# A change to a kernel

A Trainium2 kernel in raw Bass. Each change is traced through the code before it is run; then its result is given, and at the end why.

## The inputs

From the reference program:

~~~python
kernel_name = 'mk_dlrm_tower_d1_rec_r8_f79c23'
~~~

The reference program's inputs, by name, type and shape:

~~~text
r_dense_features: float32 [2048, 128]
ids: int32 [2048, 26]
tbl_0: float32 [1000, 128]
tbl_1: float32 [12500, 128]
tbl_2: float32 [1000, 128]
tbl_3: float32 [125000, 128]
tbl_4: float32 [1250, 128]
tbl_5: float32 [1000, 128]
tbl_6: float32 [12500, 128]
tbl_7: float32 [12500, 128]
tbl_8: float32 [1000, 128]
tbl_9: float32 [1250, 128]
tbl_10: float32 [1250, 128]
tbl_11: float32 [1000, 128]
tbl_12: float32 [1000, 128]
tbl_13: float32 [1250, 128]
tbl_14: float32 [12500, 128]
tbl_15: float32 [1000, 128]
tbl_16: float32 [12500, 128]
tbl_17: float32 [1000, 128]
tbl_18: float32 [12500, 128]
tbl_19: float32 [12500, 128]
tbl_20: float32 [1000, 128]
tbl_21: float32 [1000, 128]
tbl_22: float32 [1250, 128]
tbl_23: float32 [1000, 128]
tbl_24: float32 [1250, 128]
tbl_25: float32 [1000, 128]
W_top1: float32 [607, 512]
b_top1: float32 [512]
W_top2: float32 [512, 256]
b_top2: float32 [256]
W_top3: float32 [256, 1]
~~~

## The kernel

This version passes the check below.

~~~python
import numpy as np
import concourse.bass as bass
from concourse import mybir
from contextlib import ExitStack
BATCH, DIM, TABLES = 2048, 128, 26
VOCAB = [1000, 12500, 1000, 125000, 1250, 1000, 12500, 12500, 1000, 1250, 1250, 1000, 1000, 1250,
         12500, 1000, 12500, 1000, 12500, 12500, 1000, 1000, 1250, 1000, 1250, 1000]
FEATURES = TABLES + 1
PAIRS = FEATURES * (FEATURES - 1) // 2
HIDDEN1, HIDDEN2 = 512, 256
BLOCK_LOOKUPS = [10, 10, 10, 10, 9, 9, 9, 9]
LOOKUPS, FEWEST = max(BLOCK_LOOKUPS), min(BLOCK_LOOKUPS)
LOOKED_UP = [t for t in range(TABLES) if VOCAB[t] == 1000][:LOOKUPS]
ORDER = [t + 1 for t in LOOKED_UP] + [t + 1 for t in range(TABLES) if t not in LOOKED_UP] + [0]
GATHERED = [f - 1 for f in ORDER[FEWEST:-1]]
SIDE = FEATURES - 1
BAND = 5
BLOCK = 256
def pair_list():
    pairs = []
    for r0 in range(0, SIDE - 1, BAND):
        pairs += [(r, s) for r in range(r0, r0 + BAND) for s in range(r0 + BAND - 1, SIDE)]
    pairs.append((SIDE - 1, SIDE - 1))
    for i in range(BAND - 1):
        pairs += [(r0 + i, s) for r0 in range(0, SIDE - 1, BAND) for s in range(r0 + i, r0 + BAND - 1)]
    return pairs
def pair_rows():
    rows = []
    for r, s in pair_list():
        a, b = sorted((ORDER[r], ORDER[s + 1]))
        rows.append(DIM + a * FEATURES - a * (a + 1) // 2 + (b - a - 1))
    assert len(set(rows)) == PAIRS
    return rows
def dlrm_tower(nc, dense, ids_gathered, ids_looked_up, tables, w1_dense, w1_pairs, b1, w2, b2, w3, out):
    fp32, fp32r = mybir.dt.float32, mybir.dt.float32r
    i32, i16, u32 = mybir.dt.int32, mybir.dt.int16, mybir.dt.uint32
    ALU, ACT = mybir.AluOpType, mybir.ActivationFunctionType
    TILE = 128
    TILES = BATCH // TILE
    BLOCKS = BATCH // BLOCK
    UNITS = [(t, 2) for t in range(0, TILES - 2, 2)] + [(TILES - 2, 1), (TILES - 1, 1)]
    UNIT_OF = {t + i: u for u, (t, n) in enumerate(UNITS) for i in range(n)}
    def grouped(features):
        n = -(-len(features) // 4)
        return [features[len(features) * e // n:len(features) * (e + 1) // n] for e in range(n)]
    GROUP = [grouped(list(range(BLOCK_LOOKUPS[t * TILE // BLOCK], FEATURES))) for t in range(TILES)]
    GROUP_USES = [(t, e) for t in range(TILES) for e in range(len(GROUP[t]))]
    GROUP_NO = {use: n for n, use in enumerate(GROUP_USES)}
    ROW_SLOTS = 9
    CHUNKS = 8
    HALF = 16
    KCH = [128, 128, PAIRS - 256, DIM]
    N1, N2 = HIDDEN1 // 128, HIDDEN2 // 128
    HOTS = 8
    RAW, LIDS = 6, 4
    LOOKS = [(b, i) for b in range(BLOCKS) for i in range(BLOCK_LOOKUPS[b])]
    timed = []
    def at(time, *step):
        timed.append((time, len(timed), step))
    def look_time(k, h):
        b, i = LOOKS[k]
        return b - 1 + (i + h / 2) / BLOCK_LOOKUPS[b] + (0.02 if b else 0.0)
    def embed_time(t, e):
        return ((-0.35, 0.15, 0.65, 1.05, 1.6, 2.05)[t] if t < 6 else t / 2 - 0.6) + 0.24 * e / len(GROUP[t])
    for i in range(LOOKUPS):
        at(-1.6 + 0.1 * i if i >= RAW else -2.0 + i / 100, "load", i)
        at((-1.5, -1.3)[i] if i < 2 else -1.1 + 0.1 * i, "split", i)
    at(-0.55, "weights_load")
    for k in range(len(LOOKS)):
        at(look_time(k - LIDS, 1) + 0.002 if k >= LIDS else -1.995 + k / 100, "lids", k)
        for h in range(2):
            at(look_time(k - 1, h) + 0.001 if k >= 1 else -1.4 + h / 50, "hots", k, h)
            at(look_time(k, h), "look", k, h)
    for t in range(TILES):
        for e in range(len(GROUP[t])):
            at(embed_time(t, e), "embed", t, e)
        before = GROUP_NO[t, len(GROUP[t]) - 1] - ROW_SLOTS
        at(embed_time(*GROUP_USES[before]) + 0.001 if before >= 0 else -1.9, "drow", t)
        for n in (2 * t, 2 * t + 1):
            at(t // 2 + 0.03 + 0.33 * (t % 2) + 0.13 * (n % 2), "gram", n)
        at(t // 2 + 0.25 + 0.33 * (t % 2), "pairs", t)
    for j in range(6):
        at(0.2 + 0.06 * j, "weights", j)
    for u, (t, count) in enumerate(UNITS):
        begin = t // 2 + (0.67 if count == 2 else 0.46 + 0.3 * (t % 2))
        for c in range(2):
            at(begin + 0.02 * c, "z", u, c)
        for n in range(N1):
            at(begin + 0.08 + 0.08 * n, "l1", u, n)
        for n in range(N2):
            at(begin + 0.42 + 0.07 * n, "l2", u, n)
        at(begin + 0.59, "l3", u)
    STEPS = [step for _, _, step in sorted(timed)]
    def pair_of_looks(k):
        first = k - LOOKS[k][1] % 2
        return first, min(first + 1, k - LOOKS[k][1] + len([1 for b, _ in LOOKS if b == LOOKS[k][0]]) - 1)
    emb_bank_of, emb_before = {}, {}
    last_step = [None] * 3
    through = [-3, -2, -1]
    for now, s in enumerate(STEPS):
        if s[0] == "embed" or (s[0] == "look" and s[2] == 0 and pair_of_looks(s[1])[0] == s[1]):
            i = through.index(min(through))
            assert through[i] < now
            emb_bank_of[s], emb_before[s] = i, last_step[i]
            last_step[i] = s if s[0] == "embed" else ("look", pair_of_looks(s[1])[1], 1)
            through[i] = STEPS.index(last_step[i])
    mlp_uses = [s for s in STEPS if s[0] in ("z", "l1", "l2", "l3")]
    mlp_use = {s: i for i, s in enumerate(mlp_uses)}
    placed = {s: i + 1 for i, s in enumerate(s for s in STEPS if s[0] == "embed" or (
        s[0] == "look" and s[2] == 1 and pair_of_looks(s[1])[1] == s[1]))}
    over_raw = [s for s in placed if s[1] >= (BLOCK_LOOKUPS[0] if s[0] == "look" else 2)][0]
    ctx = ExitStack()
    with ctx:
        def sb(name, shape, dt=fp32):
            return ctx.enter_context(nc.sbuf_tensor(name, shape, dt))
        def sem(name):
            return ctx.enter_context(nc.semaphore(name))
        def banks(name, n):
            return [ctx.enter_context(nc.psum_tensor(f"{name}{i}", [128, 512], fp32)) for i in range(n)]
        ident = sb("ident", [128, 128])
        emb_at = nc.sbuf_base
        emb = sb("emb", [128, 2 * BLOCK, FEATURES])
        raw = nc.alloc_sbuf_tensor_at("raw", [128, RAW, CHUNKS * DIM], fp32, offset=emb_at + BLOCK * FEATURES * 4)
        room_at = nc.sbuf_base
        room = sb("room", [128, 2 * (N1 + 3) * BLOCK])
        h1h = nc.alloc_sbuf_tensor_at("h1h", [128, N1, BLOCK], fp32r, offset=room_at)
        h1l = nc.alloc_sbuf_tensor_at("h1l", [128, N1, BLOCK], fp32r, offset=room_at + N1 * BLOCK * 4)
        zh_at = room_at + 2 * N1 * BLOCK * 4
        zh = nc.alloc_sbuf_tensor_at("zh", [128, 3, BLOCK], fp32r, offset=zh_at)
        zl = nc.alloc_sbuf_tensor_at("zl", [128, 3, BLOCK], fp32r, offset=zh_at + 3 * BLOCK * 4)
        h2 = nc.alloc_sbuf_tensor_at("h2", [128, N2, BLOCK], fp32, offset=zh_at)
        w1_stage = nc.alloc_sbuf_tensor_at("w1_stage", [128, 5, HIDDEN1], fp32, offset=room_at)
        w2_stage = nc.alloc_sbuf_tensor_at("w2_stage", [128, N1, HIDDEN2], fp32, offset=room_at + 5 * HIDDEN1 * 4)
        rows = sb("rows", [128, ROW_SLOTS, 4, DIM])
        table_hl = sb("table_hl", [128, LOOKUPS, 2, CHUNKS * DIM], fp32r)
        hot = sb("hot", [128, HOTS, BLOCK], fp32r)
        lids = sb("lids", [128, LIDS, BLOCK], i16)
        dense_h = sb("dense_h", [128, 2, BLOCK], fp32r)
        dense_l = sb("dense_l", [128, 2, BLOCK], fp32r)
        w1h = sb("w1h", [128, 4, HIDDEN1], fp32r)
        w1l = sb("w1l", [128, 4, HIDDEN1], fp32r)
        w2h = sb("w2h", [128, N1, HIDDEN2], fp32r)
        w2l = sb("w2l", [128, N1, HIDDEN2], fp32r)
        pairs = sb("pairs", [128, 2, PAIRS])
        gram_sb = sb("gram_sb", [128, SIDE, 32])
        turned = sb("turned", [128, SIDE, 32])
        gather_ids = sb("gather_ids", [128, TILES, len(GATHERED)], i32)
        w3_sb = sb("w3_sb", [128, N2])
        b1_sb = sb("b1_sb", [128, N1])
        b2_sb = sb("b2_sb", [128, N2])
        row_number = sb("row_number", [128, CHUNKS])
        row_number_i = sb("row_number_i", [128, CHUNKS], i32)
        y_rows = sb("y_rows", [128, TILE])
        emb_ps = banks("emb_ps", 3)
        mix_ps = banks("mix_ps", 2)
        mlp_ps = banks("mlp_ps", 3)
        first_ids_in, ids_in = sem("first_ids_in"), sem("ids_in")
        rows_in = [sem(f"rows_in{s}") for s in range(ROW_SLOTS)]
        dense_in = [sem(f"dense_in{s}") for s in range(2)]
        raw_in = [sem(f"raw_in{s}") for s in range(RAW)]
        lids_in = [sem(f"lids_in{s}") for s in range(LIDS)]
        weights_in = sem("weights_in")
        y_out = sem("y_out")
        zeroed, const_ready = sem("zeroed"), sem("const_ready")
        hot_used = sem("hot_used")
        embeds_done = sem("embeds_done")
        grams_done = sem("grams_done")
        mlp_full = sem("mlp_full")
        table_high = sem("table_high")
        emb_placed = sem("emb_placed")
        gram_out = sem("gram_out")
        pairs_done = sem("pairs_done")
        z_high = sem("z_high")
        h1_high = sem("h1_high")
        h2_ready = sem("h2_ready")
        y_ready = sem("y_ready")
        w_high = sem("w_high")
        stage_zeroed, w1_sum = sem("stage_zeroed"), sem("w1_sum")
        mix_zeroed = sem("mix_zeroed")
        table_low = sem("table_low")
        hot_ready = sem("hot_ready")
        turn_done = sem("turn_done")
        dense_low = sem("dense_low")
        z_low = sem("z_low")
        h1_low = sem("h1_low")
        w_low = sem("w_low")
        block = ctx.enter_context(nc.Block())
        def wait(engine, semaphore, count):
            if count > 0:
                engine.wait_ge(semaphore, count)
        def run(parts):
            for what, *n in STEPS:
                if what in parts:
                    parts[what](*n)
        def emb_bank(use):
            return emb_ps[emb_bank_of[use]]
        def mlp_bank(use):
            return mlp_ps[mlp_use[use] % 3]
        def wait_emb_bank(engine, use):
            before = emb_before[use]
            if before is not None:
                what, n, e = before
                if what == "embed" and e == len(GROUP[n]) - 1:
                    engine.wait_ge(dense_low, n + 1)
                else:
                    engine.wait_ge(emb_placed, placed[before])
        def wait_mlp_bank(engine, use):
            if mlp_use[use] >= 3:
                what, u, *n = mlp_uses[mlp_use[use] - 3]
                if what == "z":
                    engine.wait_ge(z_low, 2 * u + n[0] + 1)
                elif what == "l1":
                    engine.wait_ge(h1_low, N1 * u + n[0] + 1)
                elif what == "l2":
                    engine.wait_ge(h2_ready, N2 * u + n[0] + 1)
                else:
                    engine.wait_ge(y_ready, u + 1)
        def samples(t):
            return slice(t % 4 * TILE, t % 4 * TILE + TILE)
        def dense_part(dense_x, t):
            return dense_x[:, t // 2 % 2, t % 2 * TILE:t % 2 * TILE + TILE]
        def wide(u):
            return TILE * UNITS[u][1]
        def own(u):
            t, count = UNITS[u]
            return slice(t % 2 * TILE, t % 2 * TILE + TILE * count)
        def dense_of(dense_x, u):
            return dense_x[:, UNITS[u][0] // 2 % 2, own(u)]
        def z_part(z_x, bank, u, c):
            if c == 0:
                return z_x[:, 0:2, own(u)], bank[:, :].rearrange("p (c s) -> p c s", c=2)[:, :, 0:wide(u)]
            return z_x[0:KCH[2], 2, own(u)], bank[0:KCH[2], 0:wide(u)]
        @block.sync
        def _(sp):
            def load(i):
                wait(sp, table_low, i - RAW + 1)
                sp.dma_start(raw[:, i % RAW, :], tables[LOOKED_UP[i]].rearrange("(p c) d -> p (c d)", c=CHUNKS)) \
                    .then_inc(raw_in[i % RAW], 16)
                if i == 2:
                    sp.dma_start(gather_ids[:, 1:TILES, :], ids_gathered[:, 1:TILES, :]).then_inc(ids_in, 16)
            def load_lids(k):
                wait(sp, hot_ready, CHUNKS * (k - LIDS + 1))
                b, i = LOOKS[k]
                sp.dma_start(lids[:, k % LIDS, :],
                             ids_looked_up[i:i + 1, b * BLOCK:(b + 1) * BLOCK].to_broadcast([128, BLOCK])) \
                    .then_inc(lids_in[k % LIDS], 16)
            def drow(t):
                use = GROUP_NO[t, len(GROUP[t]) - 1]
                wait(sp, embeds_done, use - ROW_SLOTS + 1)
                sp.dma_start(rows[:, use % ROW_SLOTS, len(GROUP[t][-1]) - 1, :], dense[t * TILE:(t + 1) * TILE, :]) \
                    .then_inc(dense_in[t % 2], 16)
            def weights_load():
                sp.dma_start(w1_stage[:, 0, :], w1_pairs[0:128, :]).then_inc(weights_in, 16)
                sp.dma_start(w1_stage[:, 1, :], w1_pairs[128:256, :]).then_inc(weights_in, 16)
                sp.wait_ge(stage_zeroed, 1)
                sp.dma_start(w1_stage[0:KCH[2], 2, :], w1_pairs[256:PAIRS, :]).then_inc(weights_in, 16)
                sp.dma_start(w1_stage[:, 3, :], w1_dense[0:DIM, :]).then_inc(weights_in, 16)
                sp.dma_start(w1_stage[:, 4, :], w1_dense[DIM:2 * DIM, :]).then_inc(weights_in, 16)
                sp.dma_start(w2_stage[:, :, :], w2.rearrange("(c p) n -> p c n", p=128)).then_inc(weights_in, 16)
                sp.dma_start(w3_sb[:, :], w3).then_inc(weights_in, 16)
                sp.dma_start(b1_sb[:, :], b1).then_inc(weights_in, 16)
                sp.dma_start(b2_sb[:, :], b2).then_inc(weights_in, 16)
            sp.dma_start(gather_ids[:, 0, :], ids_gathered[:, 0, :]).then_inc(first_ids_in, 16)
            run({"load": load, "lids": load_lids, "drow": drow, "weights_load": weights_load})
        @block.gpsimd
        def _(pool):
            pool.memset(ident[:, :], 0.0).then_inc(zeroed, 1)
            pool.iota(row_number_i[:, :], pattern=[[1, CHUNKS]], base=0, channel_multiplier=CHUNKS) \
                .then_inc(zeroed, 1)
            pool.wait_ge(zeroed, 2)
            pool.affine_select(out=ident[:, :], in_=ident[:, :], compare_op=ALU.not_equal, fill=1.0,
                               base=0, pattern=[[-1, 128]], channel_multiplier=1).then_inc(const_ready, 1)
            pool.tensor_copy(row_number[:, :], row_number_i[:, :]).then_inc(const_ready, 1)
            pool.wait_ge(first_ids_in, 16)
            for t in range(TILES):
                if t == 1:
                    pool.wait_ge(ids_in, 16)
                for e, group in enumerate(GROUP[t]):
                    use = GROUP_NO[t, e]
                    wait(pool, embeds_done, use - ROW_SLOTS + 1)
                    for q, f in enumerate(group):
                        if f < FEATURES - 1:
                            g = f - FEWEST
                            pool.indirect_dma_start(
                                out=rows[:, use % ROW_SLOTS, q, :], out_offset=None, in_=tables[GATHERED[g]],
                                in_offset=bass.IndirectOffsetOnAxis(ap=gather_ids[:, t, g:g + 1], axis=0),
                            ).then_inc(rows_in[use % ROW_SLOTS], 16)
        def rows_landed(use):
            return 16 * sum(len([f for f in GROUP[t][e] if f < FEATURES - 1])
                            for t, e in GROUP_USES[use % ROW_SLOTS:use + 1:ROW_SLOTS])
        @block.tensor
        def _(pe):
            def look(k, h):
                first, _ = pair_of_looks(k)
                use, i = ("look", first, 0), LOOKS[k][1]
                bank = emb_bank(use)[:, BLOCK * (k - first):BLOCK * (k - first) + BLOCK]
                if h == 0:
                    if k == first:
                        wait_emb_bank(pe, use)
                    if k < BLOCK_LOOKUPS[0]:
                        pe.wait_ge(table_low, k + 1)
                    elif k == BLOCK_LOOKUPS[0]:
                        pe.wait_ge(table_low, LOOKUPS)
                for c in range(h * CHUNKS // 2, (h + 1) * CHUNKS // 2):
                    n = k * CHUNKS + c
                    pe.wait_ge(hot_ready, n + 1)
                    cols = slice(DIM * c, DIM * c + DIM)
                    pe.matmul(bank, table_hl[:, i, 0, cols], hot[:, n % HOTS, :], start=(c == 0), stop=False)
                    pe.matmul(bank, table_hl[:, i, 1, cols], hot[:, n % HOTS, :],
                              start=False, stop=(c == CHUNKS - 1)).then_inc(hot_used, 1)
            def embed(t, e):
                use, n = ("embed", t, e), GROUP_NO[t, e]
                pe.wait_ge(rows_in[n % ROW_SLOTS], rows_landed(n))
                if e == len(GROUP[t]) - 1:
                    pe.wait_ge(dense_in[t % 2], 16 * (t // 2 + 1))
                wait_emb_bank(pe, use)
                for q in range(len(GROUP[t][e])):
                    last = pe.transpose(emb_bank(use)[:, 128 * q:128 * q + 128], rows[:, n % ROW_SLOTS, q, :], ident[:, :])
                last.then_inc(embeds_done, 1)
            def gram(n):
                t, side = n // 2, n % 2
                bank = mix_ps[n % 2]
                if side == 0:
                    b = t // 2
                    pe.wait_ge(emb_placed, max(
                        [placed["look", pair_of_looks(k)[1], 1] for k in range(len(LOOKS)) if LOOKS[k][0] == b] +
                        [placed["embed", t, e] for e in range(len(GROUP[t]))]))
                wait(pe, gram_out, n - 1)
                for q in range(HALF):
                    for j in range(4):
                        s = t % 4 * TILE + 32 * j + HALF * side + q
                        last = pe.matmul(bank[32 * j:32 * j + SIDE, SIDE * q:SIDE * q + SIDE],
                                         emb[:, s, 1:FEATURES], emb[:, s, 0:SIDE], start=True, stop=True)
                last.then_inc(grams_done, 1)
            def z(u, c):
                use = ("z", u, c)
                if c == 0:
                    pe.wait_ge(pairs_done, sum(UNITS[u]))
                wait_mlp_bank(pe, use)
                for d in ((0, 1), (2,))[c]:
                    for t in range(UNITS[u][1]):
                        at_col = BLOCK * (d % 2) + TILE * t
                        last = pe.transpose(mlp_bank(use)[0:KCH[d], at_col:at_col + TILE],
                                            pairs[:, (UNITS[u][0] + t) % 2, 128 * d:128 * d + KCH[d]], ident[:, :])
                last.then_inc(mlp_full, 1)
            def l1(u, n):
                use = ("l1", u, n)
                bank, cols = mlp_bank(use)[:, 0:wide(u)], slice(128 * n, 128 * n + 128)
                if u == 0 and n == 0:
                    pe.wait_ge(w_low, 6)
                wait_mlp_bank(pe, use)
                for c in (3, 0, 1, 2):
                    if c == 3:
                        high, low = dense_of(dense_h, u), dense_of(dense_l, u)
                        pe.wait_ge(dense_low, sum(UNITS[u]))
                    else:
                        high, low = zh[0:KCH[c], c, own(u)], zl[0:KCH[c], c, own(u)]
                        pe.wait_ge(z_low, 2 * u + c // 2 + 1)
                    k = KCH[c]
                    pe.matmul(bank, w1h[0:k, c, cols], high, start=(c == 3), stop=False)
                    pe.matmul(bank, w1l[0:k, c, cols], high, start=False, stop=False)
                    last = pe.matmul(bank, w1h[0:k, c, cols], low, start=False, stop=(c == 2))
                last.then_inc(mlp_full, 1)
            def l2(u, n):
                use = ("l2", u, n)
                bank, cols = mlp_bank(use)[:, 0:wide(u)], slice(128 * n, 128 * n + 128)
                wait_mlp_bank(pe, use)
                for c in range(N1):
                    pe.wait_ge(h1_low, N1 * u + c + 1)
                    pe.matmul(bank, w2h[:, c, cols], h1h[:, c, own(u)], start=(c == 0), stop=False)
                    pe.matmul(bank, w2l[:, c, cols], h1h[:, c, own(u)], start=False, stop=False)
                    last = pe.matmul(bank, w2h[:, c, cols], h1l[:, c, own(u)], start=False, stop=(c == N1 - 1))
                last.then_inc(mlp_full, 1)
            def l3(u):
                use = ("l3", u)
                wait_mlp_bank(pe, use)
                pe.wait_ge(h2_ready, N2 * (u + 1))
                for c in range(N2):
                    for t in range(UNITS[u][1]):
                        last = pe.matmul(mlp_bank(use)[32 * t:32 * t + 1, 0:TILE], w3_sb[:, c:c + 1],
                                         h2[:, c, own(u)][:, TILE * t:TILE * t + TILE], start=(c == 0), stop=(c == N2 - 1))
                last.then_inc(mlp_full, 1)
            pe.wait_ge(const_ready, 2)
            pe.wait_ge(mix_zeroed, 2)
            run({"look": look, "embed": embed, "gram": gram, "z": z, "l1": l1, "l2": l2, "l3": l3})
        @block.scalar
        def _(act):
            def split(i):
                act.wait_ge(raw_in[i % RAW], 16 * (i // RAW + 1))
                act.activation(table_hl[:, i, 0, :], raw[:, i % RAW, :], ACT.Copy).then_inc(table_high, 1)
            def place(step, to, bank):
                if step == over_raw:
                    act.wait_ge(table_low, LOOKUPS)
                act.activation(to, bank, ACT.Copy).then_inc(emb_placed, 1)
            def look(k, h):
                first, last = pair_of_looks(k)
                if h == 0 or k < last:
                    return
                n, i, half = last - first + 1, LOOKS[first][1], LOOKS[k][0] % 2 * BLOCK
                act.wait_ge(hot_used, CHUNKS * (k + 1))
                place(("look", k, 1), emb[:, half:half + BLOCK, i:i + n],
                      emb_bank(("look", first, 0))[:, 0:BLOCK * n].rearrange("p (k s) -> p s k", k=n))
            def embed(t, e):
                use = ("embed", t, e)
                bank, n, first = emb_bank(use), len(GROUP[t][e]), GROUP[t][e][0]
                act.wait_ge(embeds_done, GROUP_NO[t, e] + 1)
                if e == len(GROUP[t]) - 1:
                    act.activation(dense_part(dense_h, t), bank[:, 128 * n - 128:128 * n], ACT.Copy)
                place(use, emb[:, samples(t), first:first + n],
                      bank[:, 0:128 * n].rearrange("p (k s) -> p s k", k=n))
            def gram(n):
                t, side = n // 2, n % 2
                act.wait_ge(grams_done, n + 1)
                if side == 0:
                    wait(act, turn_done, t)
                act.activation(gram_sb[:, :, HALF * side:HALF * side + HALF].rearrange("p r q -> p q r"),
                               mix_ps[n % 2][:, 0:SIDE * HALF].rearrange("p (q r) -> p q r", r=SIDE), ACT.Copy) \
                    .then_inc(gram_out, 1)
            def pair_copies(t):
                act.wait_ge(turn_done, t + 1)
                if t >= 2:
                    act.wait_ge(mlp_full, mlp_use["z", UNIT_OF[t - 2], 1] + 1)
                col = 0
                for r0 in range(0, SIDE - 1, BAND):
                    wide = SIDE - (r0 + BAND - 1)
                    act.activation(pairs[:, t % 2, col:col + BAND * wide].rearrange("p (r s) -> p r s", r=BAND),
                                   turned[:, r0:r0 + BAND, r0 + BAND - 1:SIDE], ACT.Copy)
                    col += BAND * wide
                act.activation(pairs[:, t % 2, col:col + 1], turned[:, SIDE - 1, SIDE - 1:SIDE], ACT.Copy)
                col += 1
                for i in range(BAND - 1):
                    wide = BAND - 1 - i
                    last = act.activation(
                        pairs[:, t % 2, col:col + BAND * wide].rearrange("p (k s) -> p k s", k=BAND),
                        bass.AP(turned, 33 * i, [[SIDE * 32, 128], [33 * BAND, BAND], [1, wide]]), ACT.Copy)
                    col += BAND * wide
                assert col == PAIRS
                last.then_inc(pairs_done, 1)
            def z(u, c):
                act.wait_ge(mlp_full, mlp_use["z", u, c] + 1)
                if u == 0 and c == 0:
                    act.wait_ge(w_low, 6)
                high, bank = z_part(zh, mlp_bank(("z", u, c)), u, c)
                act.activation(high, bank, ACT.Copy).then_inc(z_high, 1)
            def l1(u, n):
                bank = mlp_bank(("l1", u, n))[:, 0:wide(u)]
                act.wait_ge(mlp_full, mlp_use["l1", u, n] + 1)
                act.activation(h1h[:, n, own(u)], bank, ACT.Relu, bias=b1_sb[:, n:n + 1])
                act.activation(bank, bank, ACT.Relu, bias=b1_sb[:, n:n + 1]).then_inc(h1_high, 1)
            def l2(u, n):
                use = ("l2", u, n)
                act.wait_ge(mlp_full, mlp_use[use] + 1)
                act.activation(h2[:, n, own(u)], mlp_bank(use)[:, 0:wide(u)], ACT.Relu,
                               bias=b2_sb[:, n:n + 1]).then_inc(h2_ready, 1)
            def l3(u):
                use = ("l3", u)
                act.wait_ge(mlp_full, mlp_use[use] + 1)
                wait(act, y_out, 16 * u)
                act.activation(y_rows[:, :], mlp_bank(use)[:, 0:TILE], ACT.Copy).then_inc(y_ready, 1)
                act.wait_ge(y_ready, u + 1)
                first, count = UNITS[u]
                act.dma_start(out[first * TILE:(first + count) * TILE, :].rearrange("(t s) o -> t (s o)", t=count),
                              y_rows[0:32 * count:32, :]).then_inc(y_out, 16)
            def weights(j):
                act.wait_ge(weights_in, 16 * 9)
                if j == 3:
                    act.wait_ge(w1_sum, 1)
                if j < 4:
                    act.activation(w1h[:, j, :], w1_stage[:, j, :], ACT.Copy).then_inc(w_high, 1)
                else:
                    half = slice(2 * (j - 4), 2 * (j - 4) + 2)
                    act.activation(w2h[:, half, :], w2_stage[:, half, :], ACT.Copy).then_inc(w_high, 1)
            run({"split": split, "look": look, "embed": embed, "gram": gram, "pairs": pair_copies, "z": z,
                 "l1": l1, "l2": l2, "l3": l3, "weights": weights})
            act.wait_ge(y_out, 16 * len(UNITS))
        @block.vector
        def _(dve):
            def split(i):
                dve.wait_ge(table_high, i + 1)
                dve.tensor_tensor(table_hl[:, i, 1, :], raw[:, i % RAW, :], table_hl[:, i, 0, :].bitcast(fp32),
                                  ALU.subtract).then_inc(table_low, 1)
            def hots(k, h):
                if h == 0:
                    dve.wait_ge(lids_in[k % LIDS], 16 * (k // LIDS + 1))
                for c in range(h * CHUNKS // 2, (h + 1) * CHUNKS // 2):
                    n = k * CHUNKS + c
                    wait(dve, hot_used, n - HOTS + 1)
                    dve.tensor_scalar(hot[:, n % HOTS, :], lids[:, k % LIDS, :],
                                      row_number[:, c:c + 1], None, ALU.is_equal).then_inc(hot_ready, 1)
            def embed(t, e):
                if e < len(GROUP[t]) - 1:
                    return
                use, n = ("embed", t, e), len(GROUP[t][e])
                dve.wait_ge(emb_placed, placed[use])
                dve.tensor_tensor(dense_part(dense_l, t), emb_bank(use)[:, 128 * n - 128:128 * n],
                                  dense_part(dense_h, t).bitcast(fp32), ALU.subtract).then_inc(dense_low, 1)
            def gram(n):
                if n % 2 == 0:
                    return
                t = n // 2
                dve.wait_ge(gram_out, n + 1)
                wait(dve, pairs_done, t)
                dve.transpose(turned[:, :, :].bitcast(u32), gram_sb[:, :, :].bitcast(u32)).then_inc(turn_done, 1)
            def z(u, c):
                dve.wait_ge(z_high, 2 * u + c + 1)
                low, bank = z_part(zl, mlp_bank(("z", u, c)), u, c)
                dve.tensor_tensor(low, bank, z_part(zh, mlp_bank(("z", u, c)), u, c)[0].bitcast(fp32), ALU.subtract) \
                    .then_inc(z_low, 1)
            def l1(u, n):
                dve.wait_ge(h1_high, N1 * u + n + 1)
                dve.tensor_tensor(h1l[:, n, own(u)], mlp_bank(("l1", u, n))[:, 0:wide(u)], h1h[:, n, own(u)].bitcast(fp32),
                                  ALU.subtract).then_inc(h1_low, 1)
            def weights(j):
                if j == 0:
                    dve.wait_ge(weights_in, 16 * 9)
                    dve.tensor_tensor(w1_stage[:, 3, :], w1_stage[:, 3, :], w1_stage[:, 4, :], ALU.add) \
                        .then_inc(w1_sum, 1)
                dve.wait_ge(w_high, j + 1)
                if j < 4:
                    dve.tensor_tensor(w1l[:, j, :], w1_stage[:, j, :], w1h[:, j, :].bitcast(fp32), ALU.subtract) \
                        .then_inc(w_low, 1)
                else:
                    half = slice(2 * (j - 4), 2 * (j - 4) + 2)
                    dve.tensor_tensor(w2l[:, half, :], w2_stage[:, half, :], w2h[:, half, :].bitcast(fp32),
                                      ALU.subtract).then_inc(w_low, 1)
            dve.memset(w1_stage[:, 2, :], 0.0).then_inc(stage_zeroed, 1)
            for bank in mix_ps:
                dve.memset(bank[:, :], 0.0).then_inc(mix_zeroed, 1)
            dve.wait_ge(const_ready, 2)
            run({"split": split, "hots": hots, "embed": embed, "gram": gram, "z": z, "l1": l1, "weights": weights})
def kernel(**inputs):
    import concourse.bacc as bacc
    from concourse.bass_utils import run_bass_kernel_spmd
    ids = np.asarray(inputs["ids"])
    w1 = np.asarray(inputs["W_top1"])
    low_ids = np.ascontiguousarray(ids[:, LOOKED_UP].T).view(np.int16)[:, 0::2]
    arrays = {
        "dense": np.ascontiguousarray(inputs["r_dense_features"]),
        "ids_gathered": np.ascontiguousarray(ids[:, GATHERED].reshape(-1, 128, len(GATHERED)).transpose(1, 0, 2)),
        "ids_looked_up": np.ascontiguousarray(low_ids),
        "w1_dense": np.ascontiguousarray(np.concatenate([w1[:DIM], w1[DIM + PAIRS:]])),
        "w1_pairs": np.ascontiguousarray(w1[pair_rows()]),
        "b1": np.ascontiguousarray(np.asarray(inputs["b_top1"]).reshape(-1, 128).T),
        "w2": np.ascontiguousarray(inputs["W_top2"]),
        "b2": np.ascontiguousarray(np.asarray(inputs["b_top2"]).reshape(-1, 128).T),
        "w3": np.ascontiguousarray(np.asarray(inputs["W_top3"]).reshape(-1, 128).T),
    }
    for t in range(TABLES):
        table = np.asarray(inputs[f"tbl_{t}"])
        fill = 1024 - VOCAB[t] if t in LOOKED_UP else 0
        arrays[f"table{t}"] = np.ascontiguousarray(np.pad(table, ((0, fill), (0, 0))))
    nc = bacc.Bacc("TRN2", target_bir_lowering=False, num_devices=1, dynamic_dma_scratch_size=4096)
    ap = {name: nc.dram_tensor(name, a.shape, mybir.dt.from_np(a.dtype), kind="ExternalInput").ap()
          for name, a in arrays.items()}
    out = nc.dram_tensor("y", (BATCH, 1), mybir.dt.float32, kind="ExternalOutput").ap()
    dlrm_tower(nc, ap["dense"], ap["ids_gathered"], ap["ids_looked_up"],
               [ap[f"table{t}"] for t in range(TABLES)], ap["w1_dense"], ap["w1_pairs"],
               ap["b1"], ap["w2"], ap["b2"], ap["w3"], out)
    return run_bass_kernel_spmd(nc, [arrays], core_ids=[0]).results[0]["y"]
~~~

## The check

Each version is built for the chip and then run in the instruction-level simulator with its race detector on. The run must end, and the outputs must be finite and agree with the reference within bounds. A version can fail by a data race, a semaphore race, a deadlock, NaN or inf, wrong values, a read of memory that it has not written, or a refusal by the build. The simulator fills memory that was never written with NaN and refuses most reads of bytes that still belong to an earlier tile.

## Change 1, to the kernel above

~~~diff
--- before.py
+++ after.py
@@ -48,12 +48,13 @@
     GROUP_NO = {use: n for n, use in enumerate(GROUP_USES)}
     ROW_SLOTS = 9
     CHUNKS = 8
-    HALF = 16
+    HALF, BURSTS = 16, 4
     KCH = [128, 128, PAIRS - 256, DIM]
     N1, N2 = HIDDEN1 // 128, HIDDEN2 // 128
     HOTS = 8
     RAW, LIDS = 6, 4
     LOOKS = [(b, i) for b in range(BLOCKS) for i in range(BLOCK_LOOKUPS[b])]
+    ACT_CHUNKS = (3, 7)
     timed = []
     def at(time, *step):
         timed.append((time, len(timed), step))
@@ -64,7 +65,7 @@
         return ((-0.35, 0.15, 0.65, 1.05, 1.6, 2.05)[t] if t < 6 else t / 2 - 0.6) + 0.24 * e / len(GROUP[t])
     for i in range(LOOKUPS):
         at(-1.6 + 0.1 * i if i >= RAW else -2.0 + i / 100, "load", i)
-        at((-1.5, -1.3)[i] if i < 2 else -1.1 + 0.1 * i, "split", i)
+        at((-1.35, -1.3)[i] if i < 2 else -1.1 + 0.1 * i, "split", i)
     at(-0.55, "weights_load")
     for k in range(len(LOOKS)):
         at(look_time(k - LIDS, 1) + 0.002 if k >= LIDS else -1.995 + k / 100, "lids", k)
@@ -77,12 +78,13 @@
         before = GROUP_NO[t, len(GROUP[t]) - 1] - ROW_SLOTS
         at(embed_time(*GROUP_USES[before]) + 0.001 if before >= 0 else -1.9, "drow", t)
         for n in (2 * t, 2 * t + 1):
-            at(t // 2 + 0.03 + 0.33 * (t % 2) + 0.13 * (n % 2), "gram", n)
-        at(t // 2 + 0.25 + 0.33 * (t % 2), "pairs", t)
+            for h in range(BURSTS):
+                at(t // 2 + 0.03 + 0.33 * (t % 2) + 0.15 * (n % 2) + 0.0375 * h, "gram", n, h)
+        at(t // 2 + 0.32 + 0.33 * (t % 2), "pairs", t)
     for j in range(6):
         at(0.2 + 0.06 * j, "weights", j)
     for u, (t, count) in enumerate(UNITS):
-        begin = t // 2 + (0.67 if count == 2 else 0.46 + 0.3 * (t % 2))
+        begin = t // 2 + (0.75 if count == 2 else 0.54 + 0.3 * (t % 2))
         for c in range(2):
             at(begin + 0.02 * c, "z", u, c)
         for n in range(N1):
@@ -150,6 +152,7 @@
         b2_sb = sb("b2_sb", [128, N2])
         row_number = sb("row_number", [128, CHUNKS])
         row_number_i = sb("row_number_i", [128, CHUNKS], i32)
+        minus_row = sb("minus_row", [128, CHUNKS])
         y_rows = sb("y_rows", [128, TILE])
         emb_ps = banks("emb_ps", 3)
         mix_ps = banks("mix_ps", 2)
@@ -167,6 +170,7 @@
         grams_done = sem("grams_done")
         mlp_full = sem("mlp_full")
         table_high = sem("table_high")
+        apart, hot_by_act = sem("apart"), sem("hot_by_act")
         emb_placed = sem("emb_placed")
         gram_out = sem("gram_out")
         pairs_done = sem("pairs_done")
@@ -192,6 +196,10 @@
             for what, *n in STEPS:
                 if what in parts:
                     parts[what](*n)
+        def by_scalar(n):
+            return LOOKS[n // CHUNKS][0] == 0 and n % CHUNKS in ACT_CHUNKS
+        def hots_by(scalar, n):
+            return sum(by_scalar(m) == scalar for m in range(n))
         def emb_bank(use):
             return emb_ps[emb_bank_of[use]]
         def mlp_bank(use):
@@ -239,7 +247,8 @@
                 if i == 2:
                     sp.dma_start(gather_ids[:, 1:TILES, :], ids_gathered[:, 1:TILES, :]).then_inc(ids_in, 16)
             def load_lids(k):
-                wait(sp, hot_ready, CHUNKS * (k - LIDS + 1))
+                wait(sp, hot_ready, hots_by(False, CHUNKS * (k - LIDS + 1)))
+                wait(sp, hot_by_act, hots_by(True, CHUNKS * (k - LIDS + 1)))
                 b, i = LOOKS[k]
                 sp.dma_start(lids[:, k % LIDS, :],
                              ids_looked_up[i:i + 1, b * BLOCK:(b + 1) * BLOCK].to_broadcast([128, BLOCK])) \
@@ -271,6 +280,8 @@
             pool.affine_select(out=ident[:, :], in_=ident[:, :], compare_op=ALU.not_equal, fill=1.0,
                                base=0, pattern=[[-1, 128]], channel_multiplier=1).then_inc(const_ready, 1)
             pool.tensor_copy(row_number[:, :], row_number_i[:, :]).then_inc(const_ready, 1)
+            pool.wait_ge(const_ready, 2)
+            pool.tensor_scalar(minus_row[:, :], row_number[:, :], -1.0, None, ALU.mult).then_inc(const_ready, 1)
             pool.wait_ge(first_ids_in, 16)
             for t in range(TILES):
                 if t == 1:
@@ -303,7 +314,10 @@
                         pe.wait_ge(table_low, LOOKUPS)
                 for c in range(h * CHUNKS // 2, (h + 1) * CHUNKS // 2):
                     n = k * CHUNKS + c
-                    pe.wait_ge(hot_ready, n + 1)
+                    if by_scalar(n):
+                        pe.wait_ge(hot_by_act, hots_by(True, n + 1))
+                    else:
+                        pe.wait_ge(hot_ready, hots_by(False, n + 1))
                     cols = slice(DIM * c, DIM * c + DIM)
                     pe.matmul(bank, table_hl[:, i, 0, cols], hot[:, n % HOTS, :], start=(c == 0), stop=False)
                     pe.matmul(bank, table_hl[:, i, 1, cols], hot[:, n % HOTS, :],
@@ -317,21 +331,23 @@
                 for q in range(len(GROUP[t][e])):
                     last = pe.transpose(emb_bank(use)[:, 128 * q:128 * q + 128], rows[:, n % ROW_SLOTS, q, :], ident[:, :])
                 last.then_inc(embeds_done, 1)
-            def gram(n):
+            def gram(n, h):
                 t, side = n // 2, n % 2
                 bank = mix_ps[n % 2]
-                if side == 0:
+                if h == 0 and side == 0:
                     b = t // 2
                     pe.wait_ge(emb_placed, max(
                         [placed["look", pair_of_looks(k)[1], 1] for k in range(len(LOOKS)) if LOOKS[k][0] == b] +
                         [placed["embed", t, e] for e in range(len(GROUP[t]))]))
-                wait(pe, gram_out, n - 1)
-                for q in range(HALF):
+                if h == 0:
+                    wait(pe, gram_out, n - 1)
+                for q in range(h * HALF // BURSTS, (h + 1) * HALF // BURSTS):
                     for j in range(4):
                         s = t % 4 * TILE + 32 * j + HALF * side + q
                         last = pe.matmul(bank[32 * j:32 * j + SIDE, SIDE * q:SIDE * q + SIDE],
                                          emb[:, s, 1:FEATURES], emb[:, s, 0:SIDE], start=True, stop=True)
-                last.then_inc(grams_done, 1)
+                if h == BURSTS - 1:
+                    last.then_inc(grams_done, 1)
             def z(u, c):
                 use = ("z", u, c)
                 if c == 0:
@@ -388,6 +404,21 @@
             def split(i):
                 act.wait_ge(raw_in[i % RAW], 16 * (i // RAW + 1))
                 act.activation(table_hl[:, i, 0, :], raw[:, i % RAW, :], ACT.Copy).then_inc(table_high, 1)
+            def hots(k, h):
+                for c in range(h * CHUNKS // 2, (h + 1) * CHUNKS // 2):
+                    n = k * CHUNKS + c
+                    if not by_scalar(n):
+                        continue
+                    made = hots_by(True, n)
+                    act.wait_ge(lids_in[k % LIDS], 16 * (k // LIDS + 1))
+                    wait(act, hot_used, n - HOTS + 1)
+                    if made == 0:
+                        act.wait_ge(const_ready, 3)
+                    act.activation(hot[:, n % HOTS, :], lids[:, k % LIDS, :], ACT.Abs,
+                                   bias=minus_row[:, c:c + 1]).then_inc(apart, 1)
+                    act.wait_ge(apart, made + 1)
+                    act.activation(hot[:, n % HOTS, :], hot[:, n % HOTS, :].bitcast(fp32), ACT.Relu, scale=-1.0, bias=1.0) \
+                        .then_inc(hot_by_act, 1)
             def place(step, to, bank):
                 if step == over_raw:
                     act.wait_ge(table_low, LOOKUPS)
@@ -408,7 +439,9 @@
                     act.activation(dense_part(dense_h, t), bank[:, 128 * n - 128:128 * n], ACT.Copy)
                 place(use, emb[:, samples(t), first:first + n],
                       bank[:, 0:128 * n].rearrange("p (k s) -> p s k", k=n))
-            def gram(n):
+            def gram(n, h):
+                if h < BURSTS - 1:
+                    return
                 t, side = n // 2, n % 2
                 act.wait_ge(grams_done, n + 1)
                 if side == 0:
@@ -470,7 +503,7 @@
                 else:
                     half = slice(2 * (j - 4), 2 * (j - 4) + 2)
                     act.activation(w2h[:, half, :], w2_stage[:, half, :], ACT.Copy).then_inc(w_high, 1)
-            run({"split": split, "look": look, "embed": embed, "gram": gram, "pairs": pair_copies, "z": z,
+            run({"split": split, "hots": hots, "look": look, "embed": embed, "gram": gram, "pairs": pair_copies, "z": z,
                  "l1": l1, "l2": l2, "l3": l3, "weights": weights})
             act.wait_ge(y_out, 16 * len(UNITS))
         @block.vector
@@ -484,6 +517,8 @@
                     dve.wait_ge(lids_in[k % LIDS], 16 * (k // LIDS + 1))
                 for c in range(h * CHUNKS // 2, (h + 1) * CHUNKS // 2):
                     n = k * CHUNKS + c
+                    if by_scalar(n):
+                        continue
                     wait(dve, hot_used, n - HOTS + 1)
                     dve.tensor_scalar(hot[:, n % HOTS, :], lids[:, k % LIDS, :],
                                       row_number[:, c:c + 1], None, ALU.is_equal).then_inc(hot_ready, 1)
@@ -494,8 +529,8 @@
                 dve.wait_ge(emb_placed, placed[use])
                 dve.tensor_tensor(dense_part(dense_l, t), emb_bank(use)[:, 128 * n - 128:128 * n],
                                   dense_part(dense_h, t).bitcast(fp32), ALU.subtract).then_inc(dense_low, 1)
-            def gram(n):
-                if n % 2 == 0:
+            def gram(n, h):
+                if h < BURSTS - 1 or n % 2 == 0:
                     return
                 t = n // 2
                 dve.wait_ge(gram_out, n + 1)
~~~

### Trace

1. The hunks in diff order.
 - Constants: `BURSTS = 4`, `ACT_CHUNKS = (3, 7)`.
 - Schedule: split 0 moves to -1.35; each gram becomes four steps; pairs moves to +0.32; `begin` moves to +0.75, or +0.54 for single tiles.
 - New SBUF `minus_row` (32 bytes per partition) and new semaphores `apart`, `hot_by_act`.
 - Helpers `by_scalar` and `hots_by`.
 - `load_lids` waits on two semaphores.
 - Pool writes `minus_row` and raises `const_ready` to 3.
 - PE `look` picks its semaphore per chunk; PE `gram(n, h)` is split.
 - ACT gains `hots` in slots 3 and 7 of `hot`; ACT and DVE `gram` return before the last burst; DVE `hots` skips ACT's chunks.

2. Does `minus_row` fit? Bytes per partition:
 - ident 512 + emb 55296 + room 14336 + rows 18432 = 88576.
 - + table_hl 81920 + hot 8192 + lids 2048 + dense pair 4096 = 184832.
 - + w1 pair 16384 + w2 pair 8192 + pairs 2808 + gram_sb and turned 6656 = 218872.
 - + gather_ids 16·17·4 = 1088, w3/b1/b2 32, row numbers 64, minus_row 32, y_rows 512 = 220600.

 The limit is 229376 less the requested scratch of 4096, so about 225,000. Over 4 KiB remain, more than small padding takes.

3. Who writes `minus_row` before its read? Pool's `affine_select` and `tensor_copy` each raise `const_ready`, then `pool.wait_ge(const_ready, 2)` precedes the `tensor_scalar`, which raises it to 3. That wait is needed, since the Trainium skill's GPSIMD page says Pool order alone does not order the Q7 cores. ACT waits for 3 at `made == 0`, its first use. Can PE's or DVE's wait for 2 be met by the third increment? No: the third is issued only after both others.

4. The arithmetic. `row_number[p,c]` = 8p+c. Abs gives |lid − row|, an integer of at most 1023, written as fp32r. Rounding could not bring a nonzero integer below 1. Relu(1 − x) gives 1 at 0 and 0 at 1 or more, which is what `is_equal` gave. The scalar engine evaluates func(scale·in+bias), so the signs fit. The int16 input is an SBUF read with conversion and both writes are fp32r, so the matmul operand keeps its producer type. `bias=1.0` is a float on a non-Copy function; the ScalarE page allows immediates or pointers for scale and bias, and how the builder carries 1.0 is not printed. A small doubt stays there.

5. ACT reads its own output: Abs `.then_inc(apart, 1)`, then `act.wait_ge(apart, made + 1)`. n=3: made 0, wait 1. n=7: made 1, wait 2. n=79: made 19, wait 20. Each wait follows exactly that many Abs increments, so the in-place Relu reads finished data.

6. Slot reuse in `hot`.
 - n=3 and n=7: `hot_used` count is negative or 0, no wait, fresh slots.
 - n=11, slot 3: waits `hot_used` 4, so PE finished chunk 3.
 - n=75: waits 68, chunk 67 done.
 - n=83, slot 3, is DVE's again: it waits `hot_used` 76. PE's chunk 75 came after its `hot_by_act` wait, so ACT's write of n=75 is ordered before DVE's.

 PE at n=3 waits `hot_by_act` 1; at n=4 `hot_ready` 4 (chunks 0, 1, 2, 4); at n=79 `hot_by_act` 20; at n=80 `hot_ready` 61. DVE has then issued 60 from block 0 plus one, which matches.

7. Could SP overwrite `lids` under ACT? `load_lids(4)` waits `hot_ready` 6 and `hot_by_act` 2, all of k=0. `load_lids(13)` waits for chunks of k=0..9: 60 and 20. `load_lids(17)` keeps 20, the final ACT count, with a larger `hot_ready`. For k<4 `range` of a negative number gives 0 and the wait is skipped. ACT's `lids_in` wait at c=7 precedes its Relu increment, so the next 16 on that slot's semaphore follows it; no mixed increments.

8. Does ACT's new blocking close a cycle at the start? ACT order: hots(0,0) at -1.4, hots(0,1) at -1.38, split 0 at -1.35, split 1 at -1.3. The hots need lids 0 and `const_ready` 3, neither of which depends on splits. look(0,0) at -1.0 needs `table_low` 1, produced after -1.35. hots(1,0) at -0.999 needs `hot_used` 4 from look(0,0). SP's load 6 at -1.0 needs `table_low` 1, and lids 4 at -0.948 needs hots(0). split 2 at -0.9 precedes look(2,0) at -0.8. Every wait names an earlier step of the shared order, so no cycle forms here. The last ACT hots lies near -0.15, before any gram.

9. Gram bursts. For even t: side 0 at 0.03 to 0.1425, side 1 at 0.18 to 0.2925, pairs at 0.32. Odd t: 0.36 to 0.4725, 0.51 to 0.6225, pairs 0.65. Bursts cover q = 0–3, 4–7, 8–11, 12–15, all 16. The `gram_out` wait stays at h=0: n=2 waits 1, so bank 0 was evacuated. `grams_done` rises once, at h=3; the TensorE page has matmuls completing in program order, so the earlier bursts are in. ACT reads only after that, so no bank collision. Looks and embeds between bursts use other banks, and each gram matmul is a closed start/stop group.

10. Are the embeddings placed by then? Tile 1's last embed is at 0.15+0.192 = 0.342, before gram(2,0) at 0.36. Tile 5: 2.242 before 2.36. Block looks end at b−0.03 or earlier, before b+0.03. Is `emb` overwritten during late bursts? Block 2's looks start at 1.02 and ACT has waited for grams_done of block 0 by 0.6225; tile 4's embed at 1.6 is later still. Closed.

11. Later MLP times. z(0) at 0.75 follows pairs at 0.65. l1 ends near 1.07 in step order, before ACT's overwrite of `dense_h` at about 1.79. l3 at 1.34 precedes the next z at 1.75. Unit 6's l3 is at 7.34, unit 7's z at 7.54 after pairs(14) at 7.32; unit 8's z at 7.84 after pairs(15) at 7.65. Units 7 and 8 keep their 0.3 offset and use separate halves through `own(u)`. pairs(14) waits z(6,1) at 6.77, earlier. The bank order and waits come from `mlp_uses`, rebuilt from the new STEPS; the `through` assertion depends on look/embed order, which is unchanged.

12. Call arity: all three engines' `gram` take `(n, h)` and the steps carry both. The riskiest new access is ACT's two-pass write into slots 3 and 7, closed by `act.wait_ge(apart, made + 1)` and PE's `hot_by_act` wait. No fault was found; the version should pass, with the immediate bias the residual risk.

Verdict before the run: it passes the check (chance of passing: 88 in 100).

### Result

The version passed the check.

## Why change 1 passed

A near version read memory that it had not written, or went out of bounds:

~~~text
RuntimeError: Attempt to read data for sbuf tensor hot (id: 19) accessed memory that's potentially conflicting with
  - hot_halves_57 (line 139, 
~~~

From that version to this one (the hunks that bear on the fault; 13 others are left out):

~~~diff
--- before.py
+++ after.py
@@ -135,8 +136,6 @@
         rows = sb("rows", [128, ROW_SLOTS, 4, DIM])
         table_hl = sb("table_hl", [128, LOOKUPS, 2, CHUNKS * DIM], fp32r)
-        hot_at = nc.sbuf_base
         hot = sb("hot", [128, HOTS, BLOCK], fp32r)
-        hot_halves = nc.alloc_sbuf_tensor_at("hot_halves", [128, HOTS, 2 * BLOCK], bf16, offset=hot_at)
-        lids = sb("lids", [128, LIDS, 2 * BLOCK], i16)
+        lids = sb("lids", [128, LIDS, BLOCK], i16)
         dense_h = sb("dense_h", [128, 2, BLOCK], fp32r)
         dense_l = sb("dense_l", [128, 2, BLOCK], fp32r)
@@ -494,10 +518,9 @@
                 for c in range(h * CHUNKS // 2, (h + 1) * CHUNKS // 2):
                     n = k * CHUNKS + c
+                    if by_scalar(n):
+                        continue
                     wait(dve, hot_used, n - HOTS + 1)
-                    if LOOKS[k][0] == 0:
-                        to, ids = hot_halves[:, n % HOTS, :], lids[:, k % LIDS, :]
-                    else:
-                        to, ids = hot[:, n % HOTS, :], lids[:, k % LIDS, 0:BLOCK]
-                    dve.tensor_scalar(to, ids, row_number[:, c:c + 1], None, ALU.is_equal).then_inc(hot_ready, 1)
+                    dve.tensor_scalar(hot[:, n % HOTS, :], lids[:, k % LIDS, :],
+                                      row_number[:, c:c + 1], None, ALU.is_equal).then_inc(hot_ready, 1)
             def embed(t, e):
                 if e < len(GROUP[t]) - 1:
~~~

The easiest break was ownership of the bytes of `hot`. Here every producer uses that name: DVE's `dve.tensor_scalar(hot[:, n % HOTS, :], ...)` and ACT's two activations into `hot[:, n % HOTS, :]`. PE's matmuls read `hot` too.

The near version allocated `hot_halves` at `offset=hot_at`, over `hot`. In block 0 its DVE wrote `hot_halves[:, n % HOTS, :]`. The message refuses a read of `hot` because of `hot_halves_57`; the reader is likely PE's first matmul on `hot` (instruction not named). The deciding rule is the checker's, from the message and the check's text: most reads of bytes last written under another tensor's name are refused. Harm on a chip is unclear (not run).

The kernel's own overlays (such as `raw` in `emb` and `h2` over `zh`) are read under the name that wrote them.

ACT's two passes are kept apart by `act.wait_ge(apart, made + 1)`. In block 0, PE takes slots 3 and 7 only after `hot_by_act`; in later blocks DVE fills them and PE waits on `hot_ready`. Slot reuse is ordered by `hot_used`: n=83 waits for 76, which includes chunk 75.

The trace in hindsight. The forecast was right. Steps 5 and 6 decided it: counts 60 by DVE and 20 by ACT, and 61 at n=80, recount correctly, as do the 220600 bytes of step 2. Step 7 has one slip: "For k<4 `range` of a negative number gives 0"; at k=3 the argument is 8·(3−4+1) = 0, not negative. The skipped wait is unaffected. Step 3 gives the wrong ground for `pool.wait_ge(const_ready, 2)`: the GPSIMD page's rule concerns partitions that a different core wrote, while here `row_number` is written and read from partition 0 on, so each core reads its own partitions. Whether the check would pass without that wait is not shown (not run). The pass settles step 4's open doubt about `bias=1.0` in build and simulator, not on a chip (not run). No step asked under which tensor name `hot` is written, the very point where the near version failed.

To carry over. When a second engine starts filling slots of a shared buffer, check that each slot is written under the tensor name its reader uses, that the reader is ordered after the engine that filled it (here `hot_by_act` or `hot_ready`), and the next writer after the reader (here `hot_used`).
